# A change to a kernel

A Trainium2 kernel in raw Bass. Each change is traced through the code before it is run; then its result is given, and at the end why.

## The inputs

From the reference program:

~~~python
kernel_name = 'mk_adj_ffn_d1_adj_r2_e4a65a'
~~~

The reference program's inputs, by name, type and shape:

~~~text
x: float32 [4096, 128]
adj: float32 [4096, 4096]
L0_gnn_x2: float32 [4096, 128]
L0_gnn_eps1: float32 [1]
L0_gnn_eps2: float32 [1]
L0_gnn_W1: float32 [3, 128, 128]
L0_gnn_b1: float32 [3, 128]
L0_gnn_W2: float32 [3, 128, 128]
L0_gnn_b2: float32 [3, 128]
L0_gnn_Wm: float32 [128, 256]
L0_gnn_bm: float32 [128]
L0_ffn_Wg: float32 [8, 128]
L0_ffn_bg: float32 [8]
L0_ffn_W1: float32 [8, 512, 128]
L0_ffn_b1: float32 [8, 512]
L0_ffn_W2: float32 [8, 128, 512]
L0_ffn_b2: float32 [8, 128]
~~~

## The kernel

This version passes the check below. Parts that the changes do not touch are left out, as marked.

~~~python
from contextlib import ExitStack
import concourse.bass as bass
from concourse import mybir
P = 128
N = 4096
D = 128
NB = 512
BLOCKS = N // NB
KT = N // P
JT = NB // P
E = 8
TOP = 2
HID = 512
HC = HID // P
LAYERS = 3
EPS = 1e-5
KC = 2
NC = KT // KC
RAW = 4
RING = 4
AHEAD = 3
TS = 256
TA = TS // P
GROUP_BLOCKS = (6, 2)
CAP = tuple(n * NB for n in GROUP_BLOCKS)
STRIDE = tuple(c + TS for c in CAP)
TILES = tuple((TOP * c // TS + E - 1 + 1) // 2 * 2 for c in CAP)
FIRST_TILE = (0, TILES[0])
ALL_TILES = sum(TILES)
WR = 4
WS = 2 * HID
BS = 8
# ... lines 33 to 36 left out
ALU = mybir.AluOpType
ACT = mybir.ActivationFunctionType
AX = mybir.AxisListType
C_EPS, C_CONV_B, C_BM, C_BG = 0, 2, 8, 9
C_ALL = 10
CHAIN = {0: ["h0"], 2: ["layer1"], 5: ["layer2"], 8: ["layer3"], 11: ["merge"], 13: ["rows"], 14: ["norm_a"],
         15: ["norm_b"], 17: ["normT"], 19: ["gates"], 21: ["top_a"], 22: ["top_b"], 24: ["rank"], 26: ["close"]}
LAST_CHAIN = {0: ["h0"], 1: ["layer1"], 2: ["layer2"], 3: ["layer3"], 4: ["merge"], 5: ["rows"], 6: ["norm_a", "norm_b"],
              7: ["normT"], 8: ["gates"], 9: ["top_a"], 10: ["top_b"], 11: ["rank"], 12: ["close"]}
IN_BODY_7 = 12
FIRST_STEP = 7
SPLIT_W = 12
POOL_TILES = IN_BODY_7 + 12
def plan(b):
    if b == BLOCKS:
        return [(None, [], LAST_CHAIN.get(t, []), IN_BODY_7 + t) for t in range(TILES[0] - IN_BODY_7)]
    turns = []
    for t in range(KT):
        split = [t + AHEAD] if t + AHEAD < KT or b < BLOCKS - 1 else []
        stages = [x for x in CHAIN.get(t, []) if b > 0 and (x != "close" or b == GROUP_BLOCKS[0])]
        before, after = ((t + u - FIRST_STEP) * IN_BODY_7 // (KT - FIRST_STEP) for u in range(2))
        turns.append((t, split, stages, before if b == BLOCKS - 1 and before >= 0 and after > before else None))
    return turns
def gnn_mixture(nc, adj, x, x2, wsm, wraw, wg, small, out, keepd, xs, ys):
    with ExitStack() as ctx:
        def sb(name, shape, dt=F32):
            return ctx.enter_context(nc.sbuf_tensor(name, shape, dt))
        def sem(name):
            return ctx.enter_context(nc.semaphore(name))
# ... lines 66 to 74 left out
        KEEP = NB + 2 * TOP * JT
# ... lines 76 to 78 left out
        xTl = sb("xTl", [P, NB], F32R)
        wbuf = sb("wbuf", [P, WR, WS + BS])
        wsplit = [sb(f"wsplit{m}", [P, 2, 2, HID], F32R) for m in range(2)]
        xr = sb("xr", [P, WR, TS])
        tTh = sb("tTh", [P, 2, TS], F32R)
        tTl = sb("tTl", [P, 2, TS], F32R)
        th = sb("th", [P, 2, NB])
        tHh = sb("tHh", [P, 2, 2, NB], F32R)
        tHl = sb("tHl", [P, 2, 2, NB], F32R)
        tyT = sb("tyT", [P, 2, TS])
        tyr = sb("tyr", [P, 2, TS])
        rawx2 = sb("rawx2", [P, 2, NB])
        stage_w = sb("stage_w", [P, 2 * HID])
# ... lines 92 to 96 left out
        zero = sb("zero", [P, P])
        ident = sb("ident", [P, P])
        ones = sb("ones", [P, P])
        earlier = sb("earlier", [P, P])
# ... lines 101 to 117 left out
        MT = CAP[0] // TS
# ... lines 119 to 132 left out
        with nc.sbuf_tensor("Xh", [P, KT, 2 * D], F32R) as Xh, nc.sbuf_tensor("Xl", [P, KT, 2 * D], F32R) as Xl:
# ... lines 134 to 136 left out
        acc = [ctx.enter_context(nc.psum_tensor(f"acc{i}", [P, NB], F32)) for i in range(2)]
        lay = [ctx.enter_context(nc.psum_tensor(f"lay{i}", [P, NB], F32)) for i in range(2)]
        upP = [ctx.enter_context(nc.psum_tensor(f"up{i}", [P, NB], F32)) for i in range(2)]
        tin = ctx.enter_context(nc.psum_tensor("tin", [P, NB], F32))
        ty = ctx.enter_context(nc.psum_tensor("ty", [P, NB], F32))
        def f(ap):
            return ap.bitcast(F32)
        def rows(ap):
            return ap.rearrange("p (j d) -> p j d", j=JT)
        def by_expert(ap):
            return ap.rearrange("p (j e) -> p j e", e=E)
# ... lines 148 to 163 left out
        lnT_psum, xT_hi, xT_lo = sem("lnT_psum"), sem("xT_hi"), sem("xT_lo")
        gates_psum, gates_sb, gates_rows = sem("gates_psum"), sem("gates_sb"), sem("gates_rows")
        top_step, diff_done, exp_done = sem("top_step"), sem("diff_done"), sem("exp_done")
        chosen_done, ranks, rank_step, slots_done = sem("chosen_done"), sem("ranks"), sem("rank_step"), sem("slots_done")
        scatters, scattered, table_step, tables = sem("scatters"), sem("scattered"), sem("table_step"), sem("tables")
        rows_in = [sem(f"rows_in{i}") for i in range(WR)]
        weights_in = [sem(f"weights_in{i}") for i in range(WR)]
        t_turned, t_xhi, t_xlo, t_up, t_relu = sem("t_turned"), sem("t_xhi"), sem("t_xlo"), sem("t_up"), sem("t_relu")
        t_lo, t_down, t_y, t_rows = sem("t_lo"), sem("t_down"), sem("t_y"), sem("t_rows")
        t_hi = [sem(f"t_hi{pair}") for pair in range(2)]
        t_out = sem("t_out")
        t_whi, t_wlo_pool, t_wlo_dve = ([sem(f"t_w{m}{part}") for m in ("up", "down")]
                                        for part in ("hi", "lo_pool", "lo_dve"))
        t_stored = [sem(f"t_stored{i}") for i in range(2)]
        kept_in = [sem(f"kept_in{i}") for i in range(2)]
        gather_in = [sem(f"gather_in{i}") for i in range(BLOCKS)]
        sum_step, summed = sem("sum_step"), sem("summed")
        locate_step, located = sem("locate_step"), sem("located")
        out_dma = sem("out_dma")
        LN_STEPS, TOP_STEPS, RANK_STEPS = 8, 5, 3
        def wait(eng, s, value):
            if not isinstance(value, int) or value > 0:
                eng.wait_ge(s, value)
        def at_block(t, j):
            return t[j] if isinstance(j, int) else t[bass.ds(j, 1)].rearrange("o p n -> (o p) n")
        def bodies(eng, body):
            body(0, 0, plan(0))
            body(1, 1, plan(1))
            with eng.Fori(1, GROUP_BLOCKS[0] // 2) as k:
                for par in range(2):
                    body(2 * k + par, par, plan(2))
            for b in range(GROUP_BLOCKS[0], BLOCKS + 1):
                body(b, b % 2, plan(b))
        def tile_turn(i, returned, turned, main, former):
            def has(k):
                return not isinstance(i, int) or 0 <= i + k < ALL_TILES
            if has(-2):
                returned(i - 2)
            if has(1):
                turned(i + 1)
            if has(0):
                main(i)
            if has(-1):
                former(i - 1)
        def weights_low(eng, m, i, slot):
            eng.wait_ge(t_whi[m], i + 1)
            eng.tensor_tensor(wsplit[m][:, slot % 2, 1, :], wbuf[:, slot, m * HID:(m + 1) * HID],
                              f(wsplit[m][:, slot % 2, 0, :]), ALU.subtract)\
                .then_inc(t_wlo_pool[m] if by_pool(i) else t_wlo_dve[m], 1)
        def wait_weights(eng, m, i):
            if by_pool(i):
                eng.wait_ge(t_wlo_pool[m], i + 1)
            else:
                eng.wait_ge(t_wlo_dve[m], i + 1 - POOL_TILES)
        def of_ring(i, slot):
            return i // WR + 1 if isinstance(i, int) else (i - slot) // WR + 1
        def by_pool(i):
            return isinstance(i, int) and i < POOL_TILES
        def group(i):
            return 0 if isinstance(i, int) and i < FIRST_TILE[1] else 1
        def last_tiles(eng, turn):
            lo, hi = FIRST_TILE[1], ALL_TILES
            for i in range(lo, lo + 2):
                turn(i, i % WR)
            with eng.Fori(0, (hi - lo) // WR - 1) as k:
                for u in range(WR):
                    turn(WR * k + (lo + 2 + u), (lo + 2 + u) % WR)
            for i in range(hi - 2, hi + 2):
                turn(i, i % WR)
        block = ctx.enter_context(nc.Block())
        @block.sync
        def _(sp):
            def load_x(q):
                if q >= 2:
                    sp.wait_ge(x_lo, q - 1)
                    sp.wait_ge(x2_lo, q - 1)
                sp.dma_start(th[:, q % 2, :], x[q]).then_inc(x_in[q % 2], 16)
                sp.dma_start(rawx2[:, q % 2, :], x2[q]).then_inc(x2_in[q % 2], 16)
            def load_adj(b, c):
                wait(sp, adj_lo, KT * b + KC * (c - RAW) + KC)
                sp.dma_start(raw[:, c % RAW, :], adj[b, c] if isinstance(b, int) else
                             adj[bass.ds(b, 1), c].rearrange("o p n -> (o p) n")).then_inc(raw_in[c % RAW], 16)
            def tile_rows(base):
                return base.rearrange("(p a) d -> p (a d)", a=TA)
            def load_rows(i, slot, g):
                at = sp.value_load(tab[g][0:1, 0, i_of(i, g)], min_val=0, max_val=E * STRIDE[g] - TS)
                wait(sp, t_turned, i - WR + 1)
                sp.dma_start(xr[:, slot, :], tile_rows(xs[g][bass.ds(at, TS), :])).then_inc(rows_in[slot], 16)
            def load_weights(i, slot, g):
                e = sp.value_load(tab[g][0:1, 1, i_of(i, g)], min_val=0, max_val=E - 1)
                wait(sp, t_y, i - WR + 1)
                sp.dma_start(wbuf[:, slot, :], wraw[bass.ds(e, 1)].rearrange("o p n -> (o p) n"))\
                    .then_inc(weights_in[slot], 16)
            def i_of(i, g):
                return slice(i - FIRST_TILE[g], i - FIRST_TILE[g] + 1) if isinstance(i, int) \
                    else bass.ds(i - FIRST_TILE[g], 1)
            def store_rows(i, slot, g):
                sp.wait_ge(t_out, i + 1)
                k = i - FIRST_TILE[g]
                dst = ys[g][k * TS:k * TS + TS, :] if isinstance(i, int) else ys[g][bass.ds(k * TS, TS), :]
                sp.dma_start(tile_rows(dst), tyr[:, slot % 2, :]).then_inc(t_stored[slot % 2], 16)
            def group_ready(g):
                sp.wait_ge(tables, g + 1)
                sp.wait_ge(scattered, 16 * TOP * JT * (GROUP_BLOCKS[0] if g == 0 else BLOCKS))
                sp.wait_ge(zero_out, 16 * E * (g + 1))
            def tiles(i, slot):
                if not isinstance(i, int) or i + 2 < ALL_TILES:
                    if isinstance(i, int) and i + 2 == FIRST_TILE[1]:
                        group_ready(1)
                    load_rows(i + 2, (slot + 2) % WR, group(i + 2))
                    load_weights(i + 2, (slot + 2) % WR, group(i + 2))
                if not isinstance(i, int) or i >= 2:
                    store_rows(i - 2, (slot - 2) % WR, group(i - 2))
            load_x(0)
            for c in range(2):
# ... lines 279 to 283 left out
            for c in range(2, NC):
                load_adj(0, c)
                if c % 2 == 0 and 2 + (c - 2) // 2 < BLOCKS:
                    load_x(2 + (c - 2) // 2)
            for c in range(RAW):
                load_adj(1, c)
            def body(b, par, turns):
                if isinstance(b, int) and b == 0:
                    return
                for t, (g, _, stages, tile) in enumerate(turns):
                    if g is not None and g % KC == 0 and g // KC + RAW < NC:
                        load_adj(b, g // KC + RAW)
                    elif g is not None and g % KC == 0 and (not isinstance(b, int) or b < BLOCKS - 1):
                        load_adj(b + 1, g // KC + RAW - NC)
                    if t == 2:
                        wait(sp, xn_done, b - 1)
                        sp.dma_start(xres[:, :], at_block(x, b - 1)).then_inc(xres_in, 16)
                    if isinstance(b, int) and b == BLOCKS - 1 and t == FIRST_STEP - 3:
                        group_ready(0)
                        for i in range(2):
                            load_rows(i, i, 0)
                            load_weights(i, i, 0)
                    if tile is not None:
                        tiles(tile, tile % WR)
                    if g == 28 or (g is None and "close" in stages):
                        sp.wait_ge(slots_done, b)
                        sp.dma_start(at_block(keepd, b - 1), keep[:, :]).then_inc(keep_out, 16)
# ... lines 311 to 317 left out
        def _(pool):
            def triangle(dst, compare, step):
                nc.gpsimd.affine_select(out=dst, in_=dst, compare_op=compare, fill=1.0, base=0, pattern=[[step, P]],
                                        channel_multiplier=-step).then_inc(consts, 1)
            nc.gpsimd.memset(ident[:, :], 0.0).then_inc(const_step, 1)
            nc.gpsimd.memset(earlier[:, :], 0.0).then_inc(const_step, 1)
            nc.gpsimd.memset(zero[:, :], 0.0).then_inc(const_step, 1)
            nc.gpsimd.memset(ones[:, :], 1.0).then_inc(const_step, 1)
            nc.gpsimd.memset(upto[:, :, :], 1.0).then_inc(const_step, 1)
            pool.wait_ge(const_step, 5)
            triangle(ident[:, :], ALU.not_equal, -1)
            nc.gpsimd.affine_select(out=earlier[:, :], in_=earlier[:, :], compare_op=ALU.is_ge, fill=1.0, base=0,
                                    pattern=[[-1, P]], channel_multiplier=1).then_inc(consts, 1)
            nc.gpsimd.affine_select(out=upto[:, :, :], in_=upto[:, :, :], compare_op=ALU.is_ge, fill=0.0, base=0,
                                    pattern=[[1, E], [-1, E]], channel_multiplier=0).then_inc(consts, 1)
            def counting(dst, pattern):
                nc.gpsimd.iota(dst, pattern=pattern, base=0, channel_multiplier=0,
                               allow_small_or_imprecise_dtypes=True).then_inc(consts, 1)
# ... lines 336 to 338 left out
            counting(nextslot[:, :], [[STRIDE[0], E]])
            counting(steps_of[:, :, :], [[0, E], [TS, MT]])
            counting(tilei[:, :], [[1, TILES[0]]])
            def x2_low(q):
                pool.wait_ge(x_hi, 2 * q + 1)
                nc.gpsimd.tensor_tensor(Xl[:, JT * q:JT * q + JT, D:2 * D], rows(rawx2[:, q % 2, :]),
                                        f(Xh[:, JT * q:JT * q + JT, D:2 * D]), ALU.subtract).then_inc(x2_lo, 1)
            def x_low(q):
                pool.wait_ge(x_hi, 2 * q + 2)
                nc.gpsimd.tensor_tensor(Xl[:, JT * q:JT * q + JT, 0:D], rows(th[:, q % 2, :]),
                                        f(Xh[:, JT * q:JT * q + JT, 0:D]), ALU.subtract).then_inc(x_lo, 1)
            def scatter(j, g, pieces=range(TOP * JT)):
                if 0 in pieces:
                    pool.wait_ge(slots_done, j + 1)
                    pool.sem_inc(scatters, 1)
                for p in pieces:
                    at = p % JT * D
                    pool.indirect_dma_start(
                        out=xs[g][:, :], in_=lnr[:, at:at + D], in_offset=None,
                        out_offset=bass.IndirectOffsetOnAxis(ap=slots[:, p:p + 1], axis=0)).then_inc(scattered, 16)
            def fill_behind(g):
                pool.wait_ge(ends_known, g + 1)
                for e in range(E):
                    at = pool.value_load(ends_at[g][0:1, e:e + 1], min_val=0, max_val=E * STRIDE[g] - TS)
                    pool.dma_start(xs[g][bass.ds(at, TS), :].rearrange("(p a) d -> p a d", a=TA),
                                 zero[:, :].rearrange("p (o d) -> p o d", o=1).to_broadcast([P, TA, D]))\
                        .then_inc(zero_out, 16)
            def load_kept(j):
                pool.wait_ge(keep_out, 16 * (j + 1))
                pool.dma_start(kept[:, j, :], keepd[j]).then_inc(kept_in[0 if j < GROUP_BLOCKS[0] else 1], 16)
            def gather(g):
                for k in range(2):
                    pool.wait_ge(t_stored[k], 16 * (FIRST_TILE[g] + TILES[g]) // 2)
                pool.wait_ge(located, g + 1)
                first = g * GROUP_BLOCKS[0]
                for j in range(first, first + GROUP_BLOCKS[g]):
                    for i in range(TOP * JT):
                        pool.indirect_dma_start(
                            out=gathered[:, j, i, :], out_offset=None, in_=ys[g][:, :],
                            in_offset=bass.IndirectOffsetOnAxis(ap=resrow[:, j, i:i + 1], axis=0)
                        ).then_inc(gather_in[j], 16)
            def weights(i):
                if by_pool(i + 1):
                    weights_low(pool, 0, i + 1, (i + 1) % WR)
                if by_pool(i):
                    weights_low(pool, 1, i, i % WR)
            x2_low(0)
            for q in range(1, BLOCKS):
# ... lines 387 to 396 left out
            for b in range(BLOCKS - 1, BLOCKS + 1):
                pieces = []
                for t, (_, _, stages, tile) in enumerate(plan(b)):
                    if tile == 0:
                        weights_low(pool, 0, 0, 0)
                    if tile is not None:
                        weights(tile)
                    if b == BLOCKS and t == 0:
                        pool.wait_ge(gnn_done, KT * BLOCKS)
                    if b == BLOCKS and t < GROUP_BLOCKS[0]:
                        load_kept(t)
                    if "rank" in stages:
                        pieces = list(range(TOP * JT))
                    n = 1 if b < BLOCKS else TOP * JT
                    if pieces:
                        scatter(b - 1, 1, pieces[0:n])
# ... lines 413 to 419 left out
        def _(pe):
            def three(ps, wh, wl, ih, il, start, stop):
                pe.matmul(ps, wh, ih, start=start, stop=False)
                pe.matmul(ps, wh, il, start=False, stop=False)
                return pe.matmul(ps, wl, ih, start=False, stop=stop)
            def gnn(b, par, s):
                if isinstance(b, int) and b == 0 and s % 4 == 0:
                    pe.wait_ge(x_lo, s // 4 + 1)
                    pe.wait_ge(x2_lo, s // 4 + 1)
                pe.wait_ge(adj_lo, KT * b + s + 1)
                for half in range(2):
                    if s == 0 and not (isinstance(b, int) and b < 2):
                        pe.wait_ge(h_split, 8 * (b - 2) + half + 1)
                    at = slice(half * D, half * D + D)
                    last = three(sums[par][half][:, :], Xh[:, s, at], Xl[:, s, at], Ah[:, s % RING, :],
                                 Al[:, s % RING, :], s == 0, s == KT - 1)
                    if s == KT - 1 and half == 0:
                        last.then_inc(acc_done, 1)
                last.then_inc(gnn_done, 1)
            def turn_rows(dst, src):
                for t in range(JT):
                    at = slice(t * P, t * P + P)
                    last = pe.transpose(dst[:, at], src[:, at], ident[:, :])
                return last
            def stage(name, j):
                if name.startswith("layer"):
                    l = int(name[5:])
                    for half in range(2):
                        pe.wait_ge(h_split, 8 * j + 2 * (l - 1) + half + 1)
# ... lines 449 to 453 left out
                        pe.wait_ge(h_split, 8 * j + 6 + half + 1)
                        at = slice((2 * LAYERS + half) * D, (2 * LAYERS + half + 1) * D)
                        last = three(lay[0][:, :], Wsh[:, at], Wsl[:, at], lh[:, half, :], ll[:, half, :],
                                     half == 0, half == 1)
                    last.then_inc(merge_psum, 1)
                elif name == "rows":
                    pe.wait_ge(merge_sb, j + 1)
                    turn_rows(lay[1], hbuf[:, 0, :]).then_inc(merge_rows, 1)
                elif name == "normT":
                    pe.wait_ge(ln_done, BLOCKS + j + 1)
                    turn_rows(lay[0], lnr).then_inc(lnT_psum, 1)
                elif name == "gates":
                    pe.wait_ge(xT_lo, j + 1)
                    three(lay[1][0:E, :], wgh[:, :], wgl[:, :], xTh[:, :], xTl[:, :], True, True)\
                        .then_inc(gates_psum, 1)
                elif name == "top_a":
                    pe.wait_ge(gates_sb, j + 1)
                    for t in range(JT):
                        last = pe.matmul(lay[0][:, t * E:t * E + E], hbuf[0:E, 1, t * P:t * P + P],
                                         ident[0:E, 0:E], start=True, stop=True)
                    last.then_inc(gates_rows, 1)
                elif name == "rank":
                    pe.wait_ge(chosen_done, j + 1)
                    pe.matmul(lay[1][:, 0:(JT + 1) * E], earlier[:, :], chosen[:, :], start=True, stop=False)
                    for t in range(JT):
                        m = JT - t
                        src = chosen[:, t * E:t * E + E].rearrange("p (o e) -> p o e", o=1).to_broadcast([P, m, E])
                        last = pe.matmul(lay[1][:, (t + 1) * E:(JT + 1) * E].rearrange("p (o e) -> p o e", e=E),
                                         ones[:, :], src, start=False, stop=(t == JT - 1))
                    last.then_inc(ranks, 1)
            def turn_tile(i, slot):
                pe.wait_ge(rows_in[slot], 16 * of_ring(i, slot))
                wait(pe, t_xlo, i)
                for a in range(TA):
                    at = slice(a * P, a * P + P)
                    last = pe.transpose(tin[:, at], xr[:, slot, at], ident[:, :])
                last.then_inc(t_turned, 1)
            def up_tile(i, slot):
                wait_weights(pe, 0, i)
                pe.wait_ge(t_xlo, i + 1)
                for pair in range(2):
                    wait(pe, t_relu, 2 * i - 1 + pair)
                    for half in range(2):
                        c = 2 * pair + half
                        last = three(upP[pair][:, half * TS:half * TS + TS],
                                     wsplit[0][:, slot % 2, 0, c * P:c * P + P],
                                     wsplit[0][:, slot % 2, 1, c * P:c * P + P],
                                     tTh[:, slot % 2, :], tTl[:, slot % 2, :], True, True)
                    last.then_inc(t_up, 1)
            def down_tile(i, slot):
                wait_weights(pe, 1, i)
                pe.wait_ge(t_lo, 2 * i + 2)
                wait(pe, t_out, i)
                for c in range(HC):
                    hid = (slice(None), slot % 2, c // 2, slice((c % 2) * TS, (c % 2) * TS + TS))
                    last = three(ty[:, 0:TS], wsplit[1][:, slot % 2, 0, c * P:c * P + P],
                                 wsplit[1][:, slot % 2, 1, c * P:c * P + P], tHh[hid], tHl[hid],
                                 c == 0, c == HC - 1)
                last.then_inc(t_down, 1)
            def return_tile(i, slot):
                pe.wait_ge(t_y, i + 1)
                for a in range(TA):
                    last = pe.transpose(ty[:, TS + a * P:TS + a * P + P], tyT[:, slot % 2, a * P:a * P + P], ident[:, :])
                last.then_inc(t_rows, 1)
            def tiles(i, slot):
                tile_turn(i, lambda k: return_tile(k, (slot - 2) % WR), lambda k: turn_tile(k, (slot + 1) % WR),
                          lambda k: up_tile(k, slot), lambda k: down_tile(k, (slot - 1) % WR))
            def body(b, par, turns):
                if isinstance(b, int) and b == 1:
                    pe.wait_ge(w_lo, 1)
                    pe.wait_ge(small_split, 3)
                for g, _, stages, tile in turns:
                    for name in stages:
                        if name not in ("h0", "norm_a", "norm_b", "top_b", "close"):
                            stage(name, b - 1)
                    if tile == 0:
                        turn_tile(0, 0)
                    if g is not None:
                        gnn(b, par, g)
                    if tile is not None:
                        tiles(tile, tile % WR)
            pe.wait_ge(consts, 9)
            bodies(pe, body)
            last_tiles(pe, tiles)
        @block.scalar
        def _(act):
            def high(dst, src):
                return nc.scalar.activation(dst, src, ACT.Copy)
            def adj_high(b, k):
                c, slot = k // KC, (k // KC) % RAW
                act.wait_ge(raw_in[slot], 16 * (NC // RAW * b + c // RAW + 1))
                wait(act, gnn_done, KT * b + k - RING + 1)
                high(Ah[:, k % RING, :], raw[:, slot, (k % KC) * NB:(k % KC + 1) * NB]).then_inc(adj_hi, 1)
            def x_high(q, part):
                at = slice(JT * q, JT * q + JT)
                if part == 0:
                    act.wait_ge(x2_in[q % 2], 16 * (q // 2 + 1))
                    high(Xh[:, at, D:2 * D], rows(rawx2[:, q % 2, :])).then_inc(x_hi, 1)
                    act.wait_ge(ln_step, LN_STEPS * q + 4)
                    act.activation(nrm[:, 1, :], nrm[:, 0, :], ACT.Sqrt).then_inc(sd_done, 1)
                elif part == 1:
                    act.wait_ge(ln_done, q + 1)
                    high(Xh[:, at, 0:D], rows(th[:, q % 2, :])).then_inc(x_hi, 1)
            def weights_high(m, i, slot):
                act.wait_ge(weights_in[slot], 16 * of_ring(i, slot))
                if m == 0:
                    wait(act, t_up, 2 * (i - 1))
                else:
                    wait(act, t_down, i - 1)
                high(wsplit[m][:, slot % 2, 0, :], wbuf[:, slot, m * HID:(m + 1) * HID]).then_inc(t_whi[m], 1)
            def stage(name, j, par):
                if name == "h0":
                    wait(act, merge_psum, j)
                    for half in range(2):
                        if half == 0:
                            act.wait_ge(acc_done, j + 1)
                        else:
                            act.wait_ge(gnn_done, KT * j + KT)
                        nc.scalar.activation(lh[:, half, :], sums[par][half][:, :], ACT.Copy,
                                             scale=eps1p[:, half:half + 1]).then_inc(h_hi, 1)
                elif name.startswith("layer"):
                    l = int(name[5:])
                    for half in range(2):
                        act.wait_ge(lay_done, 6 * j + 2 * (l - 1) + half + 1)
# ... lines 578 to 588 left out
                elif name == "normT":
                    act.wait_ge(lnT_psum, j + 1)
                    wait(act, gates_psum, j)
                    high(xTh[:, :], lay[0][:, :]).then_inc(xT_hi, 1)
                elif name == "gates":
                    act.wait_ge(gates_psum, j + 1)
                    nc.scalar.activation(hbuf[0:E, 1, :], lay[1][0:E, :], ACT.Identity,
                                         bias=smallS[0:E, C_BG:C_BG + 1]).then_inc(gates_sb, 1)
                elif name == "top_b":
                    act.wait_ge(diff_done, j + 1)
                    nc.scalar.activation(prob[:, 1, :], prob[:, 0, :], ACT.Exp).then_inc(exp_done, 1)
            def turned_tile(i, slot):
                act.wait_ge(t_turned, i + 1)
                wait(act, t_up, 2 * (i - 1))
                high(tTh[:, slot % 2, :], tin[:, 0:TS]).then_inc(t_xhi, 1)
                weights_high(0, i, slot)
            def relu_tile(i, slot):
                for pair in range(2):
                    wait(act, t_lo, 2 * (i - 1) + pair + 1)
                    act.wait_ge(t_up, 2 * i + pair + 1)
                    for half in range(2):
                        c, at = 2 * pair + half, slice(half * TS, half * TS + TS)
                        last = nc.scalar.activation(th[:, pair, at], upP[pair][:, at], ACT.Relu,
                                                    bias=wbuf[:, slot, WS + c:WS + c + 1])
                    last.then_inc(t_relu, 1)
                    if pair == 0:
                        wait(act, t_down, i - 1)
                        act.wait_ge(t_relu, 2 * i + 1)
                        high(tHh[:, slot % 2, 0, :], th[:, 0, :]).then_inc(t_hi[0], 1)
                weights_high(1, i, slot)
            def sum_tile(i, slot):
                wait(act, t_rows, i - 1)
                act.wait_ge(t_down, i + 1)
                nc.scalar.activation(tyT[:, slot % 2, :], ty[:, 0:TS], ACT.Identity,
                                     bias=wbuf[:, slot, WS + HC:WS + HC + 1]).then_inc(t_y, 1)
            def tiles(i, slot):
                tile_turn(i, lambda k: None, lambda k: turned_tile(k, (slot + 1) % WR),
                          lambda k: relu_tile(k, slot), lambda k: sum_tile(k, (slot - 1) % WR))
            def body(b, par, turns):
                first = isinstance(b, int) and b == 0
                for g, split, stages, tile in turns:
                    for name in stages:
                        stage(name, b - 1, 1 - par)
                    if tile == 0:
                        turned_tile(0, 0)
                    for k in split:
                        adj_high(b, k)
                    if first:
                        if g % 2 == 0 and g // 4 + 1 < BLOCKS:
                            x_high(g // 4 + 1, g % 4 // 2)
                        if g == SPLIT_W:
                            act.wait_ge(w_in, 16)
                            high(Wsh[:, :], stage_w[:, :]).then_inc(w_hi, 1)
                    if tile is not None:
                        tiles(tile, tile % WR)
            for k in range(AHEAD - 1):
                adj_high(0, k)
            for part in range(2):
                x_high(0, part)
            adj_high(0, AHEAD - 1)
            act.wait_ge(small_in, 32)
            high(wgh[:, :], wgS[:, :]).then_inc(small_split, 1)
            bodies(act, body)
            last_tiles(act, tiles)
        @block.vector
        def _(dve):
            def low(dst, src, hi):
                return nc.vector.tensor_tensor(dst, src, f(hi), ALU.subtract)
            def adj_low(b, k):
                dve.wait_ge(adj_hi, KT * b + k + 1)
                low(Al[:, k % RING, :], raw[:, (k // KC) % RAW, (k % KC) * NB:(k % KC + 1) * NB],
                    Ah[:, k % RING, :]).then_inc(adj_lo, 1)
            def variance(use, src):
# ... lines 662 to 669 left out
                dve.wait_ge(ln_step, base + 2)
                nc.vector.tensor_scalar(mean[:, :], mom[:, 0, :], 0.5, None, ALU.mult)
                nc.vector.tensor_tensor(mom[:, 3, :], mom[:, 1, :], mom[:, 1, :], ALU.mult)
                nc.vector.tensor_scalar(mom[:, 4, :], mom[:, 2, :], 1.0 / D, EPS, ALU.mult, ALU.add)\
# ... lines 674 to 695 left out
            def x_prepare(q, part):
                at = slice(JT * q, JT * q + JT)
                if part == 0:
                    dve.wait_ge(x_in[q % 2], 16 * (q // 2 + 1))
                    variance(q, th[:, q % 2, :])
                elif part == 1:
                    normalise(q, th[:, q % 2, :], th[:, q % 2, :])
                else:
                    dve.wait_ge(x_hi, 2 * q + 2)
                    low(Xl[:, at, 0:D], rows(th[:, q % 2, :]), Xh[:, at, 0:D]).then_inc(x_lo, 1)
            def stage(name, j, par):
                if name == "h0":
                    for half in range(2):
                        dve.wait_ge(h_hi, 8 * j + half + 1)
                        nc.vector.scalar_tensor_tensor(out=ll[:, half, :], in0=sums[par][half][:, :],
                                                       scalar=eps1p[:, half:half + 1], in1=f(lh[:, half, :]),
                                                       op0=ALU.mult, op1=ALU.subtract).then_inc(h_split, 1)
                elif name.startswith("layer"):
                    l = int(name[5:])
                    for half in range(2):
                        dve.wait_ge(h_hi, 8 * j + 2 * l + half + 1)
                        low(ll[:, half, :], hbuf[:, half, :], lh[:, half, :]).then_inc(h_split, 1)
                elif name == "rows":
                    dve.wait_ge(merge_rows, j + 1)
                    dve.wait_ge(xres_in, 16 * j + 16)
                    wait(dve, keep_out, 16 * j)
                    nc.vector.tensor_tensor(keep[:, 0:NB], lay[1][:, :], xres[:, :], ALU.add).then_inc(xn_done, 1)
                elif name == "norm_a":
                    dve.wait_ge(xn_done, j + 1)
                    variance(BLOCKS + j, keep)
                elif name == "norm_b":
                    wait(dve, scattered, 16 * TOP * JT * j)
                    normalise(BLOCKS + j, lnr, keep)
                elif name == "normT":
# ... lines 730 to 747 left out
                elif name == "top_b":
                    base = TOP_STEPS * j
                    dve.wait_ge(exp_done, j + 1)
                    nc.vector.tensor_scalar(prob[:, 2, :], prob[:, 1, :], 1.0, None, ALU.add).then_inc(top_step, 1)
                    dve.wait_ge(top_step, base + 4)
                    nc.vector.reciprocal(keep_p[:, 0, :], prob[:, 2, :])
# ... lines 754 to 778 left out
                elif name == "close":
                    close(0 if j < GROUP_BLOCKS[0] else 1)
            table_steps = [0]
            def close(g):
                n = TILES[g]
                def then(last):
                    table_steps[0] += 1
                    last.then_inc(table_step, 1)
                    dve.wait_ge(table_step, table_steps[0])
                def each(i):
                    return tt[:, i, 0:n]
                def wide(ap, shape):
                    return ap.rearrange("p (o e) -> p o e", o=1).to_broadcast(shape)
# ... lines 792 to 803 left out
                then(nc.vector.tensor_tensor(ge, tilei[:, 0:n].rearrange("p (i o) -> p i o", o=1)
                                             .to_broadcast([1, n, E]), wide(ends[0:1], [1, n, E]), ALU.is_ge))
                nc.vector.scalar_tensor_tensor(out=shifts, in0=tokens, scalar=float(TS), in1=bases[g][:, :],
                                               op0=ALU.mult, op1=ALU.subtract)
                then(nc.vector.tensor_tensor(ge_tiles, ge, wide(tiles_of[0:1], [1, n, E]), ALU.mult))
                nc.vector.tensor_copy(moved[g][:, 0:1], shifts[:, 0:1])
                nc.vector.tensor_tensor(moved[g][:, 1:E], shifts[:, 1:E], shifts[:, 0:E - 1], ALU.subtract)
                nc.vector.tensor_reduce(each(0), ge, AX.X, ALU.add)
                then(nc.vector.tensor_reduce(each(1), ge_tiles, AX.X, ALU.add))
                nc.vector.tensor_scalar(each(2), each(0), float(E), None, ALU.is_lt)
                nc.vector.tensor_scalar(each(4), each(0), float(STRIDE[g]), None, ALU.mult)
                then(nc.vector.tensor_tensor(each(3), tilei[:, 0:n], each(1), ALU.subtract))
                then(nc.vector.tensor_scalar(each(5), each(3), float(TS), None, ALU.mult))
                then(nc.vector.tensor_tensor(each(6), each(4), each(5), ALU.add))
                nc.vector.tensor_tensor(tab[g][:, 0, :], each(6), each(2), ALU.mult)
                nc.vector.tensor_tensor(tab[g][:, 1, :], each(0), each(2), ALU.mult).then_inc(tables, 1)
            def turned_tile(i, slot):
                dve.wait_ge(t_xhi, i + 1)
                low(tTl[:, slot % 2, :], tin[:, 0:TS], tTh[:, slot % 2, :]).then_inc(t_xlo, 1)
                if not by_pool(i):
                    weights_low(dve, 0, i, slot)
            def split_tile(i, slot):
                for pair in range(2):
                    wait(dve, t_down, i - 1)
                    dve.wait_ge(t_relu, 2 * i + pair + 1)
                    if pair == 1:
                        nc.vector.tensor_copy(tHh[:, slot % 2, pair, :], th[:, pair, :]).then_inc(t_hi[1], 1)
                    dve.wait_ge(t_hi[pair], i + 1)
                    low(tHl[:, slot % 2, pair, :], th[:, pair, :], tHh[:, slot % 2, pair, :]).then_inc(t_lo, 1)
                if not by_pool(i):
                    weights_low(dve, 1, i, slot)
            def return_tile(i, slot):
                par = slot % 2
                wait(dve, t_stored[par], 8 * (i - par))
                dve.wait_ge(t_rows, i + 1)
                nc.vector.tensor_copy(tyr[:, par, :], ty[:, TS:2 * TS]).then_inc(t_out, 1)
            def tiles(i, slot):
                tile_turn(i, lambda k: return_tile(k, (slot - 2) % WR), lambda k: turned_tile(k, (slot + 1) % WR),
                          lambda k: split_tile(k, slot), lambda k: None)
            def locate(g):
                dve.wait_ge(kept_in[g], 16 * GROUP_BLOCKS[g])
                first, n = g * GROUP_BLOCKS[0], GROUP_BLOCKS[g]
                def of_block(i, j):
                    return by_expert(beyond[:, i, j * TOP * JT * E:(j + 1) * TOP * JT * E])
                def wide(ap):
                    return ap.rearrange("p (o e) -> p o e", o=1).to_broadcast([P, TOP * JT, E])
                def slot(j):
                    return kept[:, first + j, NB + TOP * JT:KEEP]
                for j in range(n):
                    last = nc.vector.tensor_tensor(of_block(0, j), slot(j).rearrange("p (i o) -> p i o", o=1)
                                                   .to_broadcast([P, TOP * JT, E]), wide(bases[g][:, :]), ALU.is_ge)
                last.then_inc(locate_step, 1)
                dve.wait_ge(locate_step, 3 * g + 1)
                for j in range(n):
                    last = nc.vector.tensor_tensor(of_block(1, j), of_block(0, j), wide(moved[g][:, :]), ALU.mult)
                last.then_inc(locate_step, 1)
                dve.wait_ge(locate_step, 3 * g + 2)
                for j in range(n):
                    last = nc.vector.tensor_reduce(rowf[:, j, :], of_block(1, j), AX.X, ALU.add)
                last.then_inc(locate_step, 1)
                dve.wait_ge(locate_step, 3 * g + 3)
                for j in range(n):
                    last = nc.vector.tensor_tensor(resrow[:, first + j, :], rowf[:, j, :], slot(j), ALU.add)
                last.then_inc(located, 1)
            def sum_up(j):
                dve.wait_ge(gather_in[j], 16 * TOP * JT)
                for i in range(TOP):
                    for t in range(JT):
                        at = slice(t * D, t * D + D)
                        last = nc.vector.scalar_tensor_tensor(
                            out=kept[:, j, at], in0=gathered[:, j, i * JT + t, :],
                            scalar=kept[:, j, NB + i * JT + t:NB + i * JT + t + 1], in1=kept[:, j, at],
# ... lines 876 to 879 left out
                last.then_inc(summed, 1)
            def body(b, par, turns):
                for g, split, stages, tile in turns:
                    for name in stages:
                        stage(name, b - 1, 1 - par)
                    if tile == 0:
                        turned_tile(0, 0)
                    if g is None and "gates" in stages:
                        locate(0)
                    for k in split:
                        adj_low(b, k)
                    if isinstance(b, int) and b == 0 and g % 4 < 2 and g // 4 + 1 < BLOCKS:
                        x_prepare(g // 4 + 1, g % 4)
                    if tile is not None:
                        tiles(tile, tile % WR)
            for k in range(AHEAD - 1):
                adj_low(0, k)
# ... lines 897 to 911 left out
def kernel(x, adj, L0_gnn_x2, L0_gnn_eps1, L0_gnn_eps2, L0_gnn_W1, L0_gnn_b1, L0_gnn_W2, L0_gnn_b2, L0_gnn_Wm,
# ... lines 913 to 916 left out
    def row_blocks(a):
        return np.ascontiguousarray(np.asarray(a).reshape(BLOCKS, JT, P, D).transpose(0, 2, 1, 3)).reshape(BLOCKS, P, NB)
# ... lines 919 to 941 left out
    args = [nc.dram_tensor(n, a.shape, F32, kind="ExternalInput").ap() for n, a in arrays.items()]
    out = nc.dram_tensor("out_rows", (BLOCKS, P, NB), F32, kind="ExternalOutput").ap()
    keepd = nc.dram_tensor("keepd", (BLOCKS, P, NB + 2 * TOP * JT), F32, kind="Internal").ap()
    xs = [nc.dram_tensor(f"slots{g}", (E * STRIDE[g], D), F32, kind="Internal").ap() for g in range(2)]
    ys = [nc.dram_tensor(f"results{g}", (TS * TILES[g], D), F32, kind="Internal").ap() for g in range(2)]
# ... lines 947 to 951 left out
~~~

## The check

Each version is built for the chip and then run in the instruction-level simulator with its race detector on. The run must end, and the outputs must be finite and agree with the reference within bounds. A version can fail by a data race, a semaphore race, a deadlock, NaN or inf, wrong values, a read of memory that it has not written, or a refusal by the build. The simulator fills memory that was never written with NaN and refuses most reads of bytes that still belong to an earlier tile.

## Change 1, to the kernel above

~~~diff
--- before.py
+++ after.py
@@ -194,15 +194,15 @@
                     body(2 * k + par, par, plan(2))
             for b in range(GROUP_BLOCKS[0], BLOCKS + 1):
                 body(b, b % 2, plan(b))
-        def tile_turn(i, returned, turned, main, former):
+        def tile_turn(i, turned, main, returned, former):
             def has(k):
                 return not isinstance(i, int) or 0 <= i + k < ALL_TILES
-            if has(-2):
-                returned(i - 2)
             if has(1):
                 turned(i + 1)
             if has(0):
                 main(i)
+            if has(-2):
+                returned(i - 2)
             if has(-1):
                 former(i - 1)
         def weights_low(eng, m, i, slot):
@@ -484,6 +484,7 @@
             def turn_tile(i, slot):
                 pe.wait_ge(rows_in[slot], 16 * of_ring(i, slot))
                 wait(pe, t_xlo, i)
+                wait(pe, t_out, i - 3)
                 for a in range(TA):
                     at = slice(a * P, a * P + P)
                     last = pe.transpose(tin[:, at], xr[:, slot, at], ident[:, :])
@@ -503,7 +504,7 @@
             def down_tile(i, slot):
                 wait_weights(pe, 1, i)
                 pe.wait_ge(t_lo, 2 * i + 2)
-                wait(pe, t_out, i)
+                wait(pe, t_y, i)
                 for c in range(HC):
                     hid = (slice(None), slot % 2, c // 2, slice((c % 2) * TS, (c % 2) * TS + TS))
                     last = three(ty[:, 0:TS], wsplit[1][:, slot % 2, 0, c * P:c * P + P],
@@ -512,12 +513,16 @@
                 last.then_inc(t_down, 1)
             def return_tile(i, slot):
                 pe.wait_ge(t_y, i + 1)
+                if isinstance(i, int) and i + 3 >= ALL_TILES:
+                    pe.wait_ge(t_xlo, ALL_TILES)
+                else:
+                    pe.wait_ge(t_xlo, i + 4)
                 for a in range(TA):
-                    last = pe.transpose(ty[:, TS + a * P:TS + a * P + P], tyT[:, slot % 2, a * P:a * P + P], ident[:, :])
+                    last = pe.transpose(tin[:, TS + a * P:TS + a * P + P], tyT[:, slot % 2, a * P:a * P + P], ident[:, :])
                 last.then_inc(t_rows, 1)
             def tiles(i, slot):
-                tile_turn(i, lambda k: return_tile(k, (slot - 2) % WR), lambda k: turn_tile(k, (slot + 1) % WR),
-                          lambda k: up_tile(k, slot), lambda k: down_tile(k, (slot - 1) % WR))
+                tile_turn(i, lambda k: turn_tile(k, (slot + 1) % WR), lambda k: up_tile(k, slot),
+                          lambda k: return_tile(k, (slot - 2) % WR), lambda k: down_tile(k, (slot - 1) % WR))
             def body(b, par, turns):
                 if isinstance(b, int) and b == 1:
                     pe.wait_ge(w_lo, 1)
@@ -622,8 +627,8 @@
                 nc.scalar.activation(tyT[:, slot % 2, :], ty[:, 0:TS], ACT.Identity,
                                      bias=wbuf[:, slot, WS + HC:WS + HC + 1]).then_inc(t_y, 1)
             def tiles(i, slot):
-                tile_turn(i, lambda k: None, lambda k: turned_tile(k, (slot + 1) % WR),
-                          lambda k: relu_tile(k, slot), lambda k: sum_tile(k, (slot - 1) % WR))
+                tile_turn(i, lambda k: turned_tile(k, (slot + 1) % WR), lambda k: relu_tile(k, slot),
+                          lambda k: None, lambda k: sum_tile(k, (slot - 1) % WR))
             def body(b, par, turns):
                 first = isinstance(b, int) and b == 0
                 for g, split, stages, tile in turns:
@@ -836,10 +841,10 @@
                 par = slot % 2
                 wait(dve, t_stored[par], 8 * (i - par))
                 dve.wait_ge(t_rows, i + 1)
-                nc.vector.tensor_copy(tyr[:, par, :], ty[:, TS:2 * TS]).then_inc(t_out, 1)
+                nc.vector.tensor_copy(tyr[:, par, :], tin[:, TS:2 * TS]).then_inc(t_out, 1)
             def tiles(i, slot):
-                tile_turn(i, lambda k: return_tile(k, (slot - 2) % WR), lambda k: turned_tile(k, (slot + 1) % WR),
-                          lambda k: split_tile(k, slot), lambda k: None)
+                tile_turn(i, lambda k: turned_tile(k, (slot + 1) % WR), lambda k: split_tile(k, slot),
+                          lambda k: return_tile(k, (slot - 2) % WR), lambda k: None)
             def locate(g):
                 dve.wait_ge(kept_in[g], 16 * GROUP_BLOCKS[g])
                 first, n = g * GROUP_BLOCKS[0], GROUP_BLOCKS[g]
~~~

### Trace

1. The hunks in order.
- `tile_turn`: the order becomes turned(i+1), main(i), returned(i-2), former(i-1); previously returned came first. Parameters are reordered.
- PE `turn_tile`: adds `wait(pe, t_out, i - 3)` before the writes to `tin[:, 0:TS]`.
- PE `down_tile`: `wait(pe, t_out, i)` becomes `wait(pe, t_y, i)`; it writes `ty[:, 0:TS]`.
- PE `return_tile`: adds a wait on `t_xlo` (i+4, or ALL_TILES at the end); output moves from `ty[:, TS:]` to `tin[:, TS:]`.
- PE, ACT and DVE `tiles`: lambdas reordered to the new parameter order.
- DVE `return_tile`: reads `tin[:, TS:2*TS]`.

2. Lambda positions. PE passes turn_tile(slot+1), up_tile(slot), return_tile(slot-2), down_tile(slot-1), matching turned, main, returned, former. ACT passes turned_tile, relu_tile, None, sum_tile. DVE passes turned_tile, split_tile, return_tile, None. All match the signature.

3. Constants. CAP = (3072, 1024), TS = 256. TILES[0]: 2*3072/256 = 24, +7 = 31, (31+1)//2*2 = 32. TILES[1]: 8+7 = 15, giving 16. ALL_TILES = 48; FIRST_TILE = (0, 32). Block 7 holds tiles 0..11, block 8 holds 12..31, and `last_tiles` runs 32, 33, then Fori(0,3) with 4k+34..37, giving 34..45, then 46, 47, 48, 49.

4. Order on PE at turn i: turn(i+1), up(i), return(i-2), down(i-1). In return(i-2), k = i-2, and the wait is t_xlo >= k+4 = i+2. t_xlo counts DVE `turned_tile`: tile 0 gives 1, tile i+1 gives i+2. So the wait demands that DVE finish turned(i+1), whose PE transpose was issued in the same turn, before return. This is satisfiable. It orders both reads of `tin[:, 0:TS]` (ACT's high before t_xhi, DVE's low before t_xlo) before PE writes the same bank.

5. Edge of that wait. With i int and k+3 >= 48 (k >= 45, turns 47, 48, 49) it waits t_xlo >= 48. At turn 47, k = 45, has(1) is false, and the last turned was tile 47 in turn 46: t_xlo is 48. At turn 46, k = 44: k+3 = 47 < 48, wait 48, tile 47 turned in this turn. In the Fori, the symbolic k takes i+4: turn 45, k = 43, wait 47, tile 46. Correct.

6. Next turn's turn_tile(i+1) at turn i: `wait(t_out, i+1-3 = i-2)`. t_out counts DVE return tiles; i-2 means tiles 0..i-3 returned. Turn i-1 does return(i-3). Hence the DVE read of `tin[:, TS:]` for tile i-3 precedes PE's write of tile i+1 into the same bank. Initially turn_tile(0): -3, skipped; turn_tile(3): 0, skipped, at turn 2, before the first return(0) in the same turn. turn_tile(4) at turn 3 waits t_out >= 1. In symbolic bodies i = 4k+35 onward, so the value is a positive expression. Good.

7. Bank `tin` by other pairs: ACT reads tin low (t_turned wait) and DVE reads tin low after t_xhi. DVE reads tin high in return(i-2) after t_rows >= i-1, which PE raises after t_xlo >= i+2, which follows ACT's high of tile i+1. ACT's next read of tin waits t_turned for tile i+2, issued after t_out >= i-1, i.e. return(i-2) read. Could ACT and DVE overlap in the bank? No: that chain orders them.

8. Bank `ty`: PE down(i-1) writes `ty[:, 0:TS]`, ACT sum(i-1) reads after t_down >= i. down(i) waits t_y >= i, so sum(i-1) is finished. For down(0), wait(0) is skipped. No other user of ty remains: the return transposes and DVE copy have left. Formerly t_out >= i covered this through t_rows.

9. `tyT[:, slot % 2]`: sum(k) writes parity k%2; return(k-2) reads it. ACT's sum has `wait(act, t_rows, i-1)`: for tile k, t_rows >= k-1, so tiles 0..k-2 are returned. Sound. Cycle? Sum(i-1) at turn i needs t_rows >= i-2, that is return(i-3), in turn i-1 on PE. No cycle.

10. Return of tile i-2 requires t_y >= i-1, sum(i-2), done in turn i-1 on ACT after down(i-2) on PE in turn i-1. Satisfied, all earlier.

11. DVE deadlock walk at turn i: turned(i+1) waits t_xhi >= i+2; split(i) waits t_down >= i-1 (down(i-2), turn i-1), t_relu from ACT, which needs t_up(i); up(i) on PE precedes return(i-2). Then DVE return(i-2) waits t_rows >= i-1 and t_stored. PE return waits t_y (step 10) and t_xlo, delivered earlier on DVE. PE down(i-1) waits t_lo >= 2i, split(i-1), turn i-1. PE up(i) waits t_relu 2i-1+pair, from relu(i-1), turn i-1. PE turn(i+1) waits t_out >= i-2, from return(i-3) on DVE in turn i-1; DVE return(i-3) needs PE return(i-3), issued turn i-1. No cycle.

12. Does DVE returning later starve anything? t_stored[par] >= 8*(i-par): for return(2), 16, store(0) on sync, waits t_out >= 1, in sync's tiles(2): SP at turn 2 stores tile 0. Before it, SP loads rows(4), waiting t_turned >= 1, and weights(4), waiting t_y >= 1, sum(0) in turn 1. Generally SP turn i: load weights(i+2) waits t_y >= i-1, i.e. sum(i-2), turn i-1; store(i-2) waits t_out >= i-1, return(i-2), now in turn i late. SP then serves turn i+1: load_rows(i+3), needed by PE turn_tile(i+3) at turn i+2. No cycle. The group_ready(1) wait at SP turn 30 rests on slots and scatters of group 1.

13. That point needs care: group_ready(1) waits tables >= 2, from DVE `close` at plan(8) t=12 (turn 24), and scattered from pool. SP turn 30 stores tile 28 after it. DVE at block 8 reaches turn 24 without turn 30's stores. Pool scatter starts at turn 11 in its list. Closed. The pool's weights(i) uses t_whi only: weights_low 1 for tile 23 at turn 23; ACT's weights_high order is unchanged.

14. WAR on `wsplit`, tTh and tHh: turned(i+1) overwrites parity slots: ACT waits t_up >= 2i for tTh, wsplit[0]. DVE's tTl write follows t_xhi, which follows that. tHl: t_down >= i-1. xr: t_turned. Unaffected by the moved order. `wbuf` slot reuse waits t_y >= i-3, and the bias of that slot is read by sum, before t_y; DVE weights_low(1, i) read precedes down. Unaffected.

15. Transpose into `tin[:, TS:]` and has_written: fp32 transposes default to overwriting; a start clears bits only, never data. The low half holds finished data already consumed. `ty` accumulation over c = 0..3: previously the transposes shared the bank, but sequentially; now nothing intrudes during a group.

16. SP's `tyr` store reads after t_out; DVE writing tyr parity waits t_stored >= 8*(i-par): even i=4 gives 32, tiles 0 and 2. Intact. In the tail, turns 48 and 49 run return(46), return(47), with down(47) at turn 48 after return(46). Return(47) at turn 49 waits t_y >= 48, sum(47) at turn 48, whose t_rows >= 46 is return(45), turn 47. Closed.

17. Other waits that used the removed `t_out >= i` in down_tile: it ordered DVE's read of ty high before PE's write to ty; that reader now uses tin. tin's counterpart is step 6. Semaphore monotonic increments keep single incrementers: t_out DVE, t_xlo DVE, t_y ACT. Each new wait compares a count from one in-order producer. The relevant printed lines leave out nothing of these functions.

18. Forecast: no fault found. The riskiest new access is the PE transpose into `tin[:, TS:]` while the low half is read by ACT and DVE; `pe.wait_ge(t_xlo, i + 4)` closes it, and `wait(pe, t_out, i - 3)` closes the reverse direction. The version is expected to pass.

Verdict before the run: it passes the check (chance of passing: 88 in 100).

### Result

The version failed with a data race.

~~~text
PsumBankConflict: PSUM bank conflict (core 0): PE WRITE(tin) and the earlier DVE READ(tin) both use PSUM bank 6, partitions 0-31, and nothing orders them: the earlier instruction is DVE instruction #1200 and engine PE is only synchronized with DVE instructions through #1195.
Prior Instruction I-10417 : DVE TensorCopy wait:S[t_rows]>=45 out=[dt.float32@tyr_set:[[512, 128], [1, 256]]] in=[dt.float32@tin_set+256:[[512, 128], [1, 256]]]  update:S[t_out]++1
Current Instruction I-6173 :  PE Matmult wait:S[t_xlo]>=48 out=[dt.float32@tin_set+256:[[512, 128], [1, 128]]] in=[dt.float32@ident_set:[[128, 128], [1, 128]], dt.float32@tyT_set+256:[[512, 128], [1, 128]]] start_tensor_calc=True stop_tensor_calc=True is_transpose=True tile_size=(128, 128) tile_position=(0, 0) 
~~~

## Trying a fix

DVE's copy waiting t_rows>=45 is return_tile(44), reading tin[:, TS:]. PE's transpose waiting t_xlo>=48 reads tyT_set+256, parity 1, so it is return_tile(45), at turn 47. Both touch tin, bank 6. PE's t_out wait before a return sits only in the added line of turn_tile: at turn i, turn_tile(i+1) waits t_out >= i-2, which covers the copies before return_tile(i-2). At turn 47 has(1) is false, so PE's last such wait is turn 46's t_out >= 44, covering copies 0 to 43. Copy 44 is unordered. Moving the output to tin while guarding it only through turn_tile set this off. Returns 45, 46 and 47 each need t_out >= their own i. The tail branch of return_tile holds exactly those three; elsewhere turn_tile(i+3) supplies that wait.

~~~diff
--- before.py
+++ after.py
@@ -516,4 +516,5 @@
                 if isinstance(i, int) and i + 3 >= ALL_TILES:
                     pe.wait_ge(t_xlo, ALL_TILES)
+                    pe.wait_ge(t_out, i)
                 else:
                     pe.wait_ge(t_xlo, i + 4)
~~~

Returns 45, 46 and 47 now wait t_out >= 45, 46 and 47, so each write to tin follows the preceding DVE copy. No cycle arises: copy i-1 is issued one turn earlier and needs only PE return i-1 and a store of tile i-3. t_out has one in-order producer, and its next increment follows the PE return that comes after the wait. The remaining risk is a later fault hidden behind turn 47, which seems small. Chance of passing: 94 in 100.

The patched version passed the check.

The run confirms that `pe.wait_ge(t_out, i)` cures the race and that no later fault shows in the check; the patched version was not run on a chip. It gives up overlap only in the drain. Restoring `wait(pe, t_out, i)` in `down_tile` would also order these returns, but at the cost of part of the change. "needs only PE return i-1 and a store of tile i-3" is false: copy i-1 also stands behind the earlier work in DVE's queue, which for i = 45 and 46 includes `split_tile(i+1)`. PE issues what that work needs before return i, so there is still no cycle.

## Why change 1 failed

Where another engine reads a PSUM bank, TensorE may write that bank again on the same partitions only when the write is ordered after that read. In the kernel before the change, `down_tile`'s `wait(pe, t_out, i)` gave this order for the high half of `ty`, in the drain too.

A chip could give wrong results if the two overlap in time: the Trainium skill's PSUM page says a TensorE write and VectorE read on one bank and quadrant at once raise an error and corrupt data. The overwritten bytes are also still needed.

The trace in hindsight. Step 6 proved the order for turn_tile, which holds, but closed there with "Good". It never asked what orders return(k) against DVE's read of return(k-1) once turn_tile stops. Step 5 had the fact in hand: "At turn 47, k = 45, has(1) is false", t_xlo already 48. It checked that the wait could be met, not what it still proved.

Step 16 walked the tail turns and wrote "Closed" on t_y and t_rows, neither of which covers the DVE copy. Step 17 noted that the removed `t_out >= i` had ordered the read of the high half, then sent its counterpart to step 6, so the tail was lost. Step 18 named t_xlo and turn_tile's wait as closing both directions between the low and the high half, which they do. It left out the high half against itself, which neither orders for tiles 45 to 47, so its "no fault found" was false.

Listing PE's waits on DVE at turn 47 would have shown it: up_tile(47) and t_xlo reach no further than DVE's turned_tile(47) in turn 46, while return(44) comes later in that turn.

To carry over. When a buffer's reuse is protected by a wait in another pipeline stage, check the drain turns where that stage no longer runs, and check what a clamped semaphore count still proves there. A wait that is satisfiable may order nothing new.
